# A change to a kernel

A Trainium2 kernel in raw Bass. Each change is traced through the code before it is run; then its result is given, and at the end why.

## The inputs

From the reference program:

~~~python
kernel_name = 'mk_conv_preact_d1_conv_nchw256_r4_735293'
_drawn_inputs = setup_inputs
def setup_inputs(seed: int=0):
    np.random.seed(seed)
    _w = jnp.asarray
    def _rec_inputs():
        import jax
        import jax.numpy as jnp
        _gk = jax.random.key(seed)
        x = -0.0002091 + 1 * jax.random.normal(jax.random.fold_in(_gk, 1), (32, 64, 56, 56), jnp.float32)
        return x
    x = _rec_inputs()
    def _L0_conv_setup():
        import jax, jax.numpy as jnp
        import numpy as np
        B, CIN, COUT, H, W, K, KH, KW = (32, 64, 64, 56, 56, 4, 3, 3)
        STRIDE, PAD = ((1, 1), [(1, 1), (1, 1)])
        key = jax.random.key(seed)
        ks = jax.random.split(key, 8)
        s_w = 1.0 / np.sqrt(CIN * KH * KW)
        return {'x': jax.random.normal(ks[0], (B, CIN, H, W), jnp.float32), 'weight': jax.random.normal(ks[1], (K, COUT, CIN, KH, KW), jnp.float32) * s_w, 'bias': jax.random.normal(ks[2], (K, COUT), jnp.float32) * s_w, 'fc1_w': jax.random.normal(ks[3], (K, CIN), jnp.float32) / np.sqrt(CIN), 'fc1_b': jax.random.normal(ks[4], (K,), jnp.float32) * 0.01, 'fc2_w': jax.random.normal(ks[5], (K, K), jnp.float32) / np.sqrt(K), 'fc2_b': jax.random.normal(ks[6], (K,), jnp.float32) * 0.01}
    _L0_conv_all = _L0_conv_setup()
    _L0_conv_in = {k: v for k, v in _L0_conv_all.items() if k in ('weight', 'bias', 'fc1_w', 'fc1_b', 'fc2_w', 'fc2_b')}
    del _L0_conv_all
    return {'x': x, 'L0_conv_weight': _L0_conv_in['weight'], 'L0_conv_bias': _L0_conv_in['bias'], 'L0_conv_fc1_w': _L0_conv_in['fc1_w'], 'L0_conv_fc1_b': _L0_conv_in['fc1_b'], 'L0_conv_fc2_w': _L0_conv_in['fc2_w'], 'L0_conv_fc2_b': _L0_conv_in['fc2_b']}
def setup_inputs(seed=0):
    import zlib
    import numpy as np
    out = dict(_drawn_inputs(seed))
    spreads = {}
    factors = {'L0_conv_bias': 3.014,
     'L0_conv_fc1_w': 8.0,
     'L0_conv_fc1_b': 8.0,
     'L0_conv_fc2_w': 8.0,
     'L0_conv_fc2_b': 8.0}
    for name, (base, spread) in spreads.items():
        noise = np.random.default_rng([zlib.crc32(name.encode()), seed]).standard_normal(out[name].shape)
        drawn = base * np.exp(spread * noise) if base else spread * noise
        out[name] = jnp.asarray(drawn.astype(out[name].dtype))
    for name, factor in factors.items():
        out[name] = (out[name] * factor).astype(out[name].dtype)
    return out
~~~

## The kernel

This version passes the check below.

~~~python
import concourse.bass as bass
from concourse import mybir
from concourse.alu_op_type import AluOpType as ALU
from contextlib import ExitStack
B, C, H, W, K, TAPS = 32, 64, 56, 56, 4, 9
PAIRS = B // 2
P = 2 * C
PIX = H * W
PW = W + 2
PAD = (H + 2) * PW
ROWS = 8
GROUPS = H // ROWS
GN = ROWS * W
SPLIT = PAD // 2
TOP = 4 * GN
TAP_ORDER = (0, 1, 2, 6, 8, 3, 4, 5, 7)
CENTRE = TAP_ORDER.index(4)
LO_TAPS = 5
XSCALE = 512.0
WLIMIT = 32000.0
EPS = 1e-5
FC1, BIAS, B1, FC2, B2 = 0, K, 2 * K, 3 * K, 3 * K + K * K
SMALL = B2 + K
TOP_BANKS = 3
EARLY_BANKS, LATE_BANKS = range(2), range(2, GROUPS)
W_SEM = 16 * 8
H_SEM = 16 * 4
L_SEM = 16 * 2
O_SEM = 16 * 2
def dynamic_conv(nc, x, w_t, small, out):
    fp32, fp16 = mybir.dt.float32, mybir.dt.float16
    ACT, AX = mybir.ActivationFunctionType, mybir.AxisListType
    x_d = x.rearrange("(p i) c h w -> p (i c) (h w)", i=2)
    out_d = out.rearrange("(p i) c h w -> p (i c) (h w)", i=2)
    ctx = ExitStack()
    with ctx:
        def sb(name, shape, dt=fp32):
            return ctx.enter_context(nc.sbuf_tensor(name, shape, dt))
        def sem(name):
            return ctx.enter_context(nc.semaphore(name))
        x_sb = [sb(f"x{i}", [P, PIX]) for i in range(2)]
        o_sb = [sb(f"o{i}", [P, PIX]) for i in range(2)]
        xh = sb("xh", [P, PAD], fp16)
        xl = sb("xl", [P, PAD], fp16)
        LOW, BELOW, RIGHT = range(3)
        mov = [[sb(f"mov{i}{m}", [P, 3, PAD], fp16) for m in range(2)] for i in range(2)]
        w_sb = sb("w_sb", [P, K, TAPS * C])
        mix = sb("mix", [P, TAPS * C])
        wh = sb("wh", [P, TAPS * C], fp16)
        wl = sb("wl", [P, TAPS * C], fp16)
        st_hi = [[sb(f"st_hi{i}{m}", [P, TAPS * C], fp16) for m in range(2)] for i in range(2)]
        st_lo = [[sb(f"st_lo{i}{m}", [P, LO_TAPS * C], fp16) for m in range(2)] for i in range(2)]
        small_sb = sb("small_sb", [P, SMALL])
        group = sb("group", [P, P])
        image = sb("image", [P, P])
        ones = sb("ones", [P, P])
        eye = sb("eye", [P, C])
        CONSTS = (EPS, -0.5, 1.5, XSCALE, -XSCALE)
        consts = sb("consts", [P, len(CONSTS)])
        warm = sb("warm", [P, 1])
        wpart = sb("wpart", [P, 1])
        wmax = sb("wmax", [P, 1])
        stats = sb("stats", [P, GROUPS, 6])
        mv = sb("mv", [P, 2])
        dev = sb("dev", [P, 1])
        dev2 = sb("dev2", [P, 1])
        gvar = sb("gvar", [P, 1])
        pooled = sb("pooled", [P, 1])
        noff = sb("noff", [P, 1])
        var = sb("var", [P, 1])
        root = sb("root", [P, 1])
        newton = sb("newton", [P, 4])
        rstd = sb("rstd", [P, 1])
        sums = sb("sums", [P, K + 1])
        hid = sb("hid", [P, K])
        prod = sb("prod", [P, K, K])
        logit = sb("logit", [P, K])
        logit_b = sb("logit_b", [P, K])
        nmax = sb("nmax", [P, 1])
        ex = sb("ex", [P, K])
        exsum = sb("exsum", [P, 1])
        rsum = sb("rsum", [P, 1])
        bprod = sb("bprod", [P, K])
        bsum = sb("bsum", [P, 1])
        wrange = sb("wrange", [P, 1])
        wrecip = sb("wrecip", [P, 1])
        gm = [sb(f"gm{i}", [P, 2]) for i in range(2)]
        att = [sb(f"att{i}", [P, K]) for i in range(2)]
        std = [sb(f"std{i}", [P, 1]) for i in range(2)]
        xsc = [sb(f"xsc{i}", [P, 1]) for i in range(2)]
        xof = [sb(f"xof{i}", [P, 1]) for i in range(2)]
        wsc = [sb(f"wsc{i}", [P, 1]) for i in range(2)]
        par = [sb(f"par{i}", [P, 2]) for i in range(2)]
        out_par = [sb(f"out_par{i}", [P, 2]) for i in range(2)]
        acc = [ctx.enter_context(nc.psum_tensor(f"acc{t}", [P, 512], fp32)) for t in range(GROUPS)]
        tiny = ctx.enter_context(nc.psum_tensor("tiny", [P, 512], fp32))
        s_const = sem("s_const")
        s_sel = sem("s_sel")
        s_warm = sem("s_warm")
        s_zero = sem("s_zero")
        s_wpart = sem("s_wpart")
        s_wmax = sem("s_wmax")
        x_top = [sem(f"x_top{i}") for i in range(2)]
        x_bot = [sem(f"x_bot{i}") for i in range(2)]
        dch = sem("dch")
        s_stats = sem("s_stats")
        s_mv = sem("s_mv")
        s_gm = sem("s_gm")
        s_gcopy = sem("s_gcopy")
        pch = sem("pch")
        s_norm = sem("s_norm")
        s_sums = sem("s_sums")
        s_fc1 = sem("s_fc1")
        s_logit = sem("s_logit")
        s_exp = sem("s_exp")
        s_par = sem("s_par")
        s_part = sem("s_part")
        s_mix = sem("s_mix")
        s_wh = sem("s_wh")
        s_wl = sem("s_wl")
        s_xn = sem("s_xn")
        s_xh = sem("s_xh")
        s_xl = sem("s_xl")
        s_same = sem("s_same")
        w_in = [sem(f"w_in{i}") for i in range(2)]
        h_in = [sem(f"h_in{i}") for i in range(2)]
        l_in = [sem(f"l_in{i}") for i in range(2)]
        same_top = sem("same_top")
        h_top = sem("h_top")
        l_top = sem("l_top")
        s_conv = sem("s_conv")
        s_outp = sem("s_outp")
        s_res = sem("s_res")
        stored = [sem(f"stored{i}") for i in range(2)]
        def const(value):
            n = CONSTS.index(value)
            return consts[:, n:n + 1]
        def plane(t):
            return t.rearrange("p (r c) -> p r c", c=PW)
        def inner(t, half):
            r0 = half * H // 2
            return plane(t)[:, 1 + r0:1 + r0 + H // 2, 1:1 + W]
        def rows_of(t, half):
            return t.rearrange("p (r c) -> p r c", c=W)[:, half * H // 2:(half + 1) * H // 2, :]
        halves = (slice(0, C), slice(C, P))
        block = ctx.enter_context(nc.Block())
        @block.sync
        def _(sp):
            def load(p, i):
                sp.dma_start(x_sb[i][:, 0:TOP], x_d[p, :, 0:TOP]).then_inc(x_top[i], 16)
                sp.dma_start(x_sb[i][:, TOP:PIX], x_d[p, :, TOP:PIX]).then_inc(x_bot[i], 16)
            def spread_high_weights(p, i):
                sp.wait_ge(s_wh, p + 1)
                for m in range(2):
                    for half in halves:
                        sp.dma_start(st_hi[i][m][half, :], wh[halves[m], :]).then_inc(w_in[i], 16)
            def spread_low_weights(p, i):
                sp.wait_ge(s_wl, p + 1)
                for m in range(2):
                    own, other = halves[m], halves[1 - m]
                    sp.dma_start(st_lo[i][m][own, :], wl[own, 0:LO_TAPS * C]).then_inc(w_in[i], 16)
                    sp.dma_start(st_lo[i][m][other, 0:(LO_TAPS - 1) * C],
                                 wl[own, LO_TAPS * C:TAPS * C]).then_inc(w_in[i], 16)
            def send_high(i, start, stop, signal):
                for kind, shift in ((BELOW, PW), (RIGHT, 1)):
                    for m in range(2):
                        own, other = halves[m], halves[1 - m]
                        first = max(start - shift, 0)
                        sp.dma_start(mov[i][m][other, kind, first:stop - shift],
                                     xh[own, first + shift:stop]).then_inc(signal, 16)
            def send_low(i, start, stop, signal):
                for m in range(2):
                    own, other = halves[m], halves[1 - m]
                    sp.dma_start(mov[i][m][other, LOW, start:stop], xl[own, start:stop]).then_inc(signal, 16)
            def spread_high(p, i, free):
                sp.wait_ge(s_xh, 2 * (p + 1))
                if free:
                    sp.wait_ge(s_conv, GROUPS * (p - 1))
                send_high(i, 0, PAD, h_in[i])
            def spread_low(p, i):
                sp.wait_ge(s_xl, 2 * (p + 1))
                send_low(i, 0, PAD, l_in[i])
            def store_top(p, i):
                sp.wait_ge(s_res, GROUPS * p + TOP // GN)
                sp.dma_start(out_d[p, :, 0:TOP], o_sb[i][:, 0:TOP]).then_inc(stored[i], 16)
            def store_bottom(p, i):
                sp.wait_ge(s_res, GROUPS * (p + 1))
                sp.dma_start(out_d[p, :, TOP:PIX], o_sb[i][:, TOP:PIX]).then_inc(stored[i], 16)
            def step(p, i, more, free=True):
                spread_high(p, i, free)
                spread_low(p, i)
                if more:
                    load(p + 2, i)
                spread_high_weights(p, i)
                spread_low_weights(p, i)
                store_top(p - 1, 1 - i)
                store_bottom(p - 1, 1 - i)
            sp.dma_start(x_sb[0][:, 0:TOP], x_d[0, :, 0:TOP]).then_inc(x_top[0], 16)
            sp.dma_start(x_sb[0][:, TOP:PIX], x_d[0, :, TOP:PIX]).then_inc(x_bot[0], 16)
            sp.dma_start(small_sb[:], small).then_inc(s_const, 16)
            for half in halves:
                sp.dma_start(w_sb[half, :, :], w_t).then_inc(s_const, 16)
            load(1, 1)
            sp.wait_ge(s_xh, 1)
            send_high(0, 0, SPLIT, h_top)
            sp.wait_ge(s_xh, 2)
            send_high(0, SPLIT, PAD, h_in[0])
            spread_high_weights(0, 0)
            sp.wait_ge(s_xl, 1)
            send_low(0, 0, SPLIT, l_top)
            spread_low_weights(0, 0)
            sp.wait_ge(s_xl, 2)
            send_low(0, SPLIT, PAD, l_in[0])
            load(2, 0)
            step(1, 1, True, free=False)
            with sp.Fori(1, PAIRS // 2 - 1) as q:
                step(2 * q, 0, True)
                step(2 * q + 1, 1, True)
            step(PAIRS - 2, 0, False)
            step(PAIRS - 1, 1, False)
            store_top(PAIRS - 1, 1)
            for t in range(TOP // GN, GROUPS):
                sp.wait_ge(s_res, GROUPS * (PAIRS - 1) + t + 1)
                bank = slice(t * GN, (t + 1) * GN)
                sp.dma_start(out_d[PAIRS - 1, :, bank], o_sb[1][:, bank]).then_inc(stored[1], 16)
            sp.wait_ge(stored[0], O_SEM * PAIRS // 2)
            sp.wait_ge(stored[1], O_SEM * PAIRS // 2 + 16 * (GROUPS - 1 - TOP // GN))
        @block.gpsimd
        def _(pool):
            nc.gpsimd.memset(group[:], 0.5)
            nc.gpsimd.memset(image[:], 1.0)
            nc.gpsimd.memset(ones[:], 1.0)
            nc.gpsimd.memset(eye[:], 0.0)
            for n, value in enumerate(CONSTS):
                last = nc.gpsimd.memset(consts[:, n:n + 1], value)
            last.then_inc(s_sel, 1)
            pool.wait_ge(s_sel, 1)
            pairs_of = group[:].rearrange("k (g j) -> k g j", j=2)
            nc.gpsimd.affine_select(out=pairs_of, in_=pairs_of, compare_op=ALU.is_ge, fill=0.0, base=0,
                                    pattern=[[-2, P // 2], [0, 2]], channel_multiplier=1).then_inc(s_sel, 1)
            pool.wait_ge(s_sel, 2)
            nc.gpsimd.affine_select(out=pairs_of, in_=pairs_of, compare_op=ALU.is_ge, fill=0.0, base=1,
                                    pattern=[[2, P // 2], [0, 2]], channel_multiplier=-1).then_inc(s_sel, 1)
            low = image[:, 0:C]
            nc.gpsimd.affine_select(out=low, in_=low, compare_op=ALU.is_ge, fill=0.0, base=C - 1,
                                    pattern=[[0, C]], channel_multiplier=-1)
            high = image[:, C:P]
            nc.gpsimd.affine_select(out=high, in_=high, compare_op=ALU.is_ge, fill=0.0, base=-C,
                                    pattern=[[0, C]], channel_multiplier=1)
            nc.gpsimd.affine_select(out=eye[:], in_=eye[:], compare_op=ALU.not_equal, fill=1.0, base=0,
                                    pattern=[[-1, C]], channel_multiplier=1).then_inc(s_sel, 1)
            pool.wait_ge(s_sel, 4)
            nc.gpsimd.affine_select(out=eye[:], in_=eye[:], compare_op=ALU.not_equal, fill=1.0, base=-C,
                                    pattern=[[-1, C]], channel_multiplier=1).then_inc(s_sel, 1)
            CHAIN = 12
            def link(n, ins):
                ins.then_inc(pch, 1)
                pool.wait_ge(pch, n)
            def group_stats(p, i):
                n = CHAIN * p
                tt = nc.gpsimd.tensor_tensor
                pool.wait_ge(s_gcopy, p + 1)
                link(n + 1, tt(dev[:], mv[:, 0:1], gm[i][:, 0:1], ALU.subtract))
                link(n + 2, tt(dev2[:], dev[:], dev[:], ALU.mult))
                link(n + 3, tt(gvar[:], dev2[:], gm[i][:, 1:2], ALU.add))
                link(n + 4, tt(var[:], gvar[:], const(EPS), ALU.add))
                link(n + 5, tt(root[:], var[:], const(-0.5), ALU.pow))
                link(n + 6, tt(newton[:, 0:1], root[:], root[:], ALU.mult))
                link(n + 7, tt(newton[:, 1:2], newton[:, 0:1], var[:], ALU.mult))
                link(n + 8, tt(newton[:, 2:3], newton[:, 1:2], const(-0.5), ALU.mult))
                link(n + 9, tt(newton[:, 3:4], newton[:, 2:3], const(1.5), ALU.add))
                link(n + 10, tt(rstd[:], root[:], newton[:, 3:4], ALU.mult))
                tt(std[i][:], var[:], rstd[:], ALU.mult)
                tt(sums[:, K:K + 1], var[:], rstd[:], ALU.mult)
                tt(xsc[i][:], rstd[:], const(XSCALE), ALU.mult)
                link(n + 11, tt(pooled[:], dev[:], rstd[:], ALU.mult))
                tt(sums[:, 0:K], small_sb[:, FC1:FC1 + K], pooled[:].to_broadcast([P, K]),
                   ALU.mult).then_inc(s_sums, 1)
                link(n + 12, tt(noff[:], gm[i][:, 0:1], const(-XSCALE), ALU.mult))
                tt(xof[i][:], noff[:], rstd[:], ALU.mult).then_inc(s_norm, 1)
            pool.wait_ge(s_const, 16 * 3)
            group_stats(0, 0)
            pool.wait_ge(s_wpart, 1)
            nc.gpsimd.partition_all_reduce(wmax[:], wpart[:], P, bass.bass_isa.ReduceOp.max).then_inc(s_wmax, 1)
            group_stats(1, 1)
            with pool.Fori(1, PAIRS // 2) as q:
                group_stats(2 * q, 0)
                group_stats(2 * q + 1, 1)
        @block.vector
        def _(dve):
            LINKS = 11
            def link(n, ins):
                ins.then_inc(dch, 1)
                dve.wait_ge(dch, n)
            def channel_stats(p, i, nth, banks=range(GROUPS)):
                for t in banks:
                    if t == 0:
                        dve.wait_ge(x_top[i], 16 * nth)
                    if t == TOP // GN:
                        dve.wait_ge(x_bot[i], 16 * nth)
                    last = nc.vector.bn_stats(stats[:, t, :], x_sb[i][:, t * GN:(t + 1) * GN])
                if t == GROUPS - 1:
                    last.then_inc(s_stats, 1)
                    dve.wait_ge(s_stats, p + 1)
            def channel_moments():
                nc.vector.bn_aggr(mv[:], stats[:]).then_inc(s_mv, 1)
            def logits(p, i, first=False):
                n = LINKS * p
                dve.wait_ge(s_fc1, p + 1)
                link(n + 1, nc.vector.tensor_tensor(hid[:], tiny[:, 2:2 + K], small_sb[:, B1:B1 + K], ALU.add))
                fc2 = small_sb[:, FC2:FC2 + K * K].rearrange("p (j k) -> p j k", k=K)
                link(n + 2, nc.vector.scalar_tensor_tensor(
                    out=prod[:], in0=hid[:].unsqueeze(1).to_broadcast([P, K, K]), scalar=0.0, in1=fc2,
                    op0=ALU.max, op1=ALU.mult))
                link(n + 3, nc.vector.tensor_reduce(logit[:], prod[:], AX.X, ALU.add))
                link(n + 4, nc.vector.tensor_tensor(logit_b[:], logit[:], small_sb[:, B2:B2 + K], ALU.add))
                nc.vector.tensor_reduce(nmax[:], logit_b[:], AX.X, ALU.max, negate=True).then_inc(s_logit, 1)
                if first:
                    dve.wait_ge(s_wmax, 1)
                link(n + 5, nc.vector.tensor_scalar(wrange[:], tiny[:, 2 + K:3 + K], wmax[:], None, ALU.add))
                link(n + 6, nc.vector.reciprocal(wrecip[:], wrange[:]))
                nc.vector.tensor_scalar(wsc[i][:], wrecip[:], WLIMIT, None, ALU.mult)
                nc.vector.tensor_scalar(par[i][:, 0:1], wrange[:], 1.0 / (WLIMIT * XSCALE), None, ALU.mult)
            def softmax(p, i):
                n = LINKS * p
                dve.wait_ge(s_exp, p + 1)
                link(n + 7, nc.vector.tensor_reduce(exsum[:], ex[:], AX.X, ALU.add))
                link(n + 8, nc.vector.reciprocal(rsum[:], exsum[:]))
                link(n + 9, nc.vector.tensor_scalar(att[i][:], ex[:], rsum[:], None, ALU.mult))
                link(n + 10, nc.vector.tensor_tensor(bprod[:], att[i][:], small_sb[:, BIAS:BIAS + K], ALU.mult))
                link(n + 11, nc.vector.tensor_reduce(bsum[:], bprod[:], AX.X, ALU.add))
                nc.vector.tensor_tensor(par[i][:, 1:2], bsum[:], gm[i][:, 0:1], ALU.add).then_inc(s_par, 1)
            def mixture(p, i):
                for k in range(K):
                    share = dict(out=mix[:], in0=w_sb[:, k, :])
                    if k == 0:
                        last = nc.vector.tensor_scalar(**share, scalar1=att[i][:, 0:1], scalar2=None, op0=ALU.mult)
                    else:
                        last = nc.vector.scalar_tensor_tensor(**share, scalar=att[i][:, k:k + 1], in1=mix[:],
                                                              op0=ALU.mult, op1=ALU.add)
                    last.then_inc(s_part, 1)
                    dve.wait_ge(s_part, K * p + k + 1)
                centre = mix[:, CENTRE * C:(CENTRE + 1) * C]
                nc.vector.scalar_tensor_tensor(out=centre, in0=eye[:], scalar=std[i][:], in1=centre,
                                               op0=ALU.mult, op1=ALU.add).then_inc(s_mix, 1)
            def low_weights(p, i, before):
                dve.wait_ge(s_wh, p + 1)
                if before is not None:
                    dve.wait_ge(w_in[1 - i], W_SEM * before)
                nc.vector.scalar_tensor_tensor(out=wl[:], in0=mix[:], scalar=wsc[i][:], in1=wh[:],
                                               op0=ALU.mult, op1=ALU.subtract).then_inc(s_wl, 1)
            def low_inputs(p, i, before, parts=range(2)):
                if before is not None:
                    dve.wait_ge(l_in[1 - i], L_SEM * before)
                for half in parts:
                    dve.wait_ge(s_xn, 2 * p + half + 1)
                    dve.wait_ge(s_xh, 2 * p + half + 1)
                    nc.vector.tensor_tensor(inner(xl, half), rows_of(x_sb[i], half),
                                            inner(xh, half), ALU.subtract).then_inc(s_xl, 1)
            def keep_params(p, i, free):
                dve.wait_ge(s_par, p + 1)
                if free:
                    dve.wait_ge(s_res, GROUPS * (p - 1))
                nc.vector.tensor_copy(out_par[i][:], par[i][:]).then_inc(s_outp, 1)
            def copy_high(p, i, kind, free, part=slice(0, PAD), signal=s_same):
                if free:
                    dve.wait_ge(s_conv, GROUPS * (p - 1))
                for m in range(2):
                    own = halves[m]
                    last = nc.vector.tensor_copy(mov[i][m][own, kind, part].bitcast(fp32),
                                                 xh[own, part].bitcast(fp32))
                last.then_inc(signal, 1)
            def step(p, i, nth, before, free=True, more=True):
                if more:
                    channel_stats(p + 1, 1 - i, nth)
                keep_params(p, i, free)
                if more:
                    channel_moments()
                mixture(p, i)
                low_inputs(p, i, before)
                copy_high(p, i, BELOW, free)
                low_weights(p, i, before)
                if more:
                    logits(p + 1, 1 - i)
                copy_high(p, i, RIGHT, free)
                copy_high(p, i, LOW, free)
                if more:
                    softmax(p + 1, 1 - i)
            nc.vector.memset(warm[:], 0.0).then_inc(s_warm, 1)
            nc.vector.memset(xh[:].bitcast(fp32), 0.0)
            nc.vector.memset(xl[:].bitcast(fp32), 0.0)
            for i in range(2):
                for m in range(2):
                    last = nc.vector.memset(st_lo[i][m][halves[1 - m], (LO_TAPS - 1) * C:LO_TAPS * C], 0.0)
            last.then_inc(s_zero, 1)
            channel_stats(0, 0, 1)
            channel_moments()
            dve.wait_ge(s_const, 16 * 3)
            nc.vector.tensor_reduce(wpart[:], w_sb[:], AX.XY, ALU.max,
                                    apply_absolute_value=True).then_inc(s_wpart, 1)
            dve.wait_ge(s_mv, 1)
            channel_stats(1, 1, 1, EARLY_BANKS)
            logits(0, 0, first=True)
            softmax(0, 0)
            mixture(0, 0)
            low_inputs(0, 0, None, (0,))
            low_weights(0, 0, None)
            for kind in (BELOW, RIGHT, LOW):
                copy_high(0, 0, kind, False, slice(0, SPLIT), same_top)
            low_inputs(0, 0, None, (1,))
            channel_stats(1, 1, 1, LATE_BANKS)
            keep_params(0, 0, False)
            channel_moments()
            logits(1, 1)
            softmax(1, 1)
            keep_params(1, 1, False)
            mixture(1, 1)
            dve.wait_ge(l_top, L_SEM)
            low_inputs(1, 1, 1)
            copy_high(1, 1, BELOW, False)
            low_weights(1, 1, 1)
            copy_high(1, 1, RIGHT, False)
            copy_high(1, 1, LOW, False)
            channel_stats(2, 0, 2)
            channel_moments()
            logits(2, 0)
            softmax(2, 0)
            with dve.Fori(1, PAIRS // 2 - 1) as q:
                step(2 * q, 0, q + 1, q)
                step(2 * q + 1, 1, q + 2, q + 1)
            step(PAIRS - 2, 0, PAIRS // 2, PAIRS // 2 - 1)
            step(PAIRS - 1, 1, None, PAIRS // 2, more=False)
        @block.scalar
        def _(act):
            def normalise(p, i, parts=range(2)):
                act.wait_ge(s_norm, p + 1)
                for half in parts:
                    v = rows_of(x_sb[i], half)
                    nc.scalar.activation(v, v, ACT.Identity, bias=xof[i][:], scale=xsc[i][:]).then_inc(s_xn, 1)
            def high_weights(p, i, before):
                act.wait_ge(s_mix, p + 1)
                if before is not None:
                    act.wait_ge(w_in[1 - i], W_SEM * before)
                nc.scalar.activation(wh[:], mix[:], ACT.Copy, scale=wsc[i][:]).then_inc(s_wh, 1)
            def high_inputs(p, i, before):
                if before is not None:
                    act.wait_ge(s_same, 3 * p)
                    act.wait_ge(h_in[1 - i], H_SEM * before)
                for half in range(2):
                    act.wait_ge(s_xn, 2 * p + half + 1)
                    nc.scalar.activation(inner(xh, half), rows_of(x_sb[i], half), ACT.Copy).then_inc(s_xh, 1)
            def high_from_x(i, half):
                act.wait_ge(s_norm, 1)
                nc.scalar.activation(inner(xh, half), rows_of(x_sb[i], half), ACT.Identity,
                                     bias=xof[i][:], scale=xsc[i][:]).then_inc(s_xh, 1)
            def copy_bottom():
                for kind in (BELOW, RIGHT, LOW):
                    for m in range(2):
                        own = halves[m]
                        last = nc.scalar.activation(mov[0][m][own, kind, SPLIT:PAD], xh[own, SPLIT:PAD], ACT.Copy)
                    last.then_inc(s_same, 1)
            def group_copy(p, i):
                act.wait_ge(s_gm, p + 1)
                nc.scalar.activation(gm[i][:], tiny[:, 0:2], ACT.Copy).then_inc(s_gcopy, 1)
            def exponentials(p):
                act.wait_ge(s_logit, p + 1)
                nc.scalar.activation(ex[:], logit_b[:], ACT.Exp, bias=nmax[:]).then_inc(s_exp, 1)
            def results(p, i, t, before):
                if t == 0:
                    act.wait_ge(s_outp, p + 1)
                    if before is not None:
                        act.wait_ge(stored[i], O_SEM * before)
                act.wait_ge(s_conv, GROUPS * p + t + 1)
                nc.scalar.activation(o_sb[i][:, t * GN:(t + 1) * GN], acc[t][:, 0:GN], ACT.Identity,
                                     bias=out_par[i][:, 1:2], scale=out_par[i][:, 0:1]).then_inc(s_res, 1)
            def step(p, i, before, res_before=None, more=True):
                def out(*banks):
                    for t in banks:
                        results(p - 1, 1 - i, t, res_before)
                out(0)
                if more:
                    group_copy(p + 1, 1 - i)
                high_weights(p, i, before)
                out(1, 2)
                if more:
                    normalise(p + 1, 1 - i)
                out(3)
                if more:
                    exponentials(p + 1)
                out(4, 5)
                if more:
                    high_inputs(p + 1, 1 - i, before + 1 if i == 0 else before)
                out(6)
            act.wait_ge(s_warm, 1)
            nc.scalar.activation(warm[:], warm[:], ACT.Exp)
            act.wait_ge(s_zero, 1)
            group_copy(0, 0)
            high_from_x(0, 0)
            exponentials(0)
            normalise(0, 0, (0,))
            high_from_x(0, 1)
            act.wait_ge(s_xh, 2)
            normalise(0, 0, (1,))
            high_weights(0, 0, None)
            copy_bottom()
            group_copy(1, 1)
            normalise(1, 1)
            exponentials(1)
            act.wait_ge(same_top, 3)
            act.wait_ge(h_top, H_SEM)
            high_inputs(1, 1, 1)
            for t in range(GROUPS):
                if t == TOP_BANKS:
                    high_weights(1, 1, 1)
                results(0, 0, t, None)
            group_copy(2, 0)
            normalise(2, 0)
            exponentials(2)
            high_inputs(2, 0, 1)
            step(2, 0, 1)
            with act.Fori(1, PAIRS // 2 - 1) as q:
                step(2 * q + 1, 1, q + 1, q)
                step(2 * q + 2, 0, q + 1, q)
            step(PAIRS - 1, 1, PAIRS // 2, PAIRS // 2 - 1, more=False)
            for t in range(GROUPS):
                results(PAIRS - 1, 1, t, PAIRS // 2 - 1)
        @block.tensor
        def _(pe):
            def group_means(p):
                pe.wait_ge(s_mv, p + 1)
                nc.tensor.matmul(tiny[:, 0:2], group[:], mv[:], start=True, stop=True).then_inc(s_gm, 1)
            def image_sums(p):
                pe.wait_ge(s_sums, p + 1)
                nc.tensor.matmul(tiny[:, 2:3 + K], image[:], sums[:], start=True, stop=True).then_inc(s_fc1, 1)
            def convolve(p, i, t, nth, free, top=False):
                if free:
                    pe.wait_ge(s_res, GROUPS * (p - 1) + t + 1)
                blocks = [(st_lo, n, BELOW, 0, n) for n in range(3)]
                blocks += [(st_lo, 3, RIGHT, 2, 0), (st_lo, 4, LOW, 2, 2)]
                blocks += [(st_hi, n, LOW, tap // 3, tap % 3) for n, tap in enumerate(TAP_ORDER)]
                for n, (st, slot, kind, kh, kw) in enumerate(blocks):
                    if t == 0 and kind != blocks[n - 1][2]:
                        ready = (BELOW, RIGHT, LOW).index(kind) + 1
                        if top:
                            pe.wait_ge(same_top, ready)
                        else:
                            pe.wait_ge(s_same, 3 * p + ready)
                        if kind == LOW:
                            pe.wait_ge(*((l_top, L_SEM) if top else (l_in[i], L_SEM * nth)))
                    for m in range(2):
                        r0 = t * ROWS + kh
                        last = nc.tensor.matmul(acc[t][halves[m], 0:GN], st[i][m][:, slot * C:(slot + 1) * C],
                                                plane(mov[i][m][:, kind, :])[:, r0:r0 + ROWS, kw:kw + W],
                                                start=n == 0, stop=n == len(blocks) - 1)
                last.then_inc(s_conv, 1)
            def step(p, i, nth, free=True, visits=((1, group_means, 2), (3, image_sums, 2))):
                pe.wait_ge(w_in[i], W_SEM * nth)
                pe.wait_ge(h_in[i], H_SEM * nth)
                for t in range(GROUPS):
                    convolve(p, i, t, nth, free)
                    for bank, sums_of, ahead in visits:
                        if t == bank:
                            sums_of(p + ahead)
            pe.wait_ge(s_sel, 5)
            group_means(0)
            image_sums(0)
            pe.wait_ge(w_in[0], W_SEM)
            pe.wait_ge(h_top, H_SEM)
            for t in range(TOP_BANKS):
                convolve(0, 0, t, 1, False, top=True)
                if t == 0:
                    group_means(1)
                if t == 2:
                    image_sums(1)
            pe.wait_ge(h_in[0], H_SEM)
            pe.wait_ge(l_in[0], L_SEM)
            pe.wait_ge(s_same, 3)
            for t in range(TOP_BANKS, GROUPS):
                convolve(0, 0, t, 1, False)
            step(1, 1, 1, visits=((0, group_means, 1), (2, image_sums, 1), (4, group_means, 2), (6, image_sums, 2)))
            with pe.Fori(1, PAIRS // 2 - 1) as q:
                step(2 * q, 0, q + 1)
                step(2 * q + 1, 1, q + 1)
            step(PAIRS - 2, 0, PAIRS // 2, visits=())
            step(PAIRS - 1, 1, PAIRS // 2, visits=())
def kernel(x, L0_conv_weight, L0_conv_bias, L0_conv_fc1_w, L0_conv_fc1_b, L0_conv_fc2_w, L0_conv_fc2_b):
    import numpy as np
    import concourse.bacc as bacc
    from concourse.bass_utils import run_bass_kernel_spmd
    w = np.asarray(L0_conv_weight).reshape(K, C, C, TAPS)[..., list(TAP_ORDER)]
    arrays = {
        "x": np.ascontiguousarray(x),
        "w_t": np.ascontiguousarray(w.transpose(2, 0, 3, 1).reshape(C, K, TAPS * C)),
        "small": np.ascontiguousarray(np.concatenate([
            np.tile(np.asarray(L0_conv_fc1_w).T, (2, 1)),
            np.tile(np.asarray(L0_conv_bias).T, (2, 1)),
            np.tile(np.asarray(L0_conv_fc1_b)[None], (P, 1)),
            np.tile(np.asarray(L0_conv_fc2_w).reshape(1, K * K), (P, 1)),
            np.tile(np.asarray(L0_conv_fc2_b)[None], (P, 1)),
        ], axis=1)),
    }
    nc = bacc.Bacc("TRN2", target_bir_lowering=False, num_devices=1)
    ins = [nc.dram_tensor(n, a.shape, mybir.dt.from_np(a.dtype), kind="ExternalInput").ap()
           for n, a in arrays.items()]
    out = nc.dram_tensor("out", (B, C, H, W), mybir.dt.float32, kind="ExternalOutput").ap()
    dynamic_conv(nc, *ins, out)
    r = run_bass_kernel_spmd(nc, [arrays], core_ids=[0])
    return r.results[0]["out"]
~~~

## The check

Each version is built for the chip and then run in the instruction-level simulator with its race detector on. The run must end, and the outputs must be finite and agree with the reference within bounds. A version can fail by a data race, a semaphore race, a deadlock, NaN or inf, wrong values, a read of memory that it has not written, or a refusal by the build. The simulator fills memory that was never written with NaN and refuses most reads of bytes that still belong to an earlier tile.

## Change 1, to the kernel above

~~~diff
--- before.py
+++ after.py
@@ -58,6 +58,7 @@
         CONSTS = (EPS, -0.5, 1.5, XSCALE, -XSCALE)
         consts = sb("consts", [P, len(CONSTS)])
         warm = sb("warm", [P, 1])
+        spare = sb("spare", [P, 1])
         wpart = sb("wpart", [P, 1])
         wmax = sb("wmax", [P, 1])
         stats = sb("stats", [P, GROUPS, 6])
@@ -125,9 +126,11 @@
         w_in = [sem(f"w_in{i}") for i in range(2)]
         h_in = [sem(f"h_in{i}") for i in range(2)]
         l_in = [sem(f"l_in{i}") for i in range(2)]
+        act_same = sem("act_same")
         same_top = sem("same_top")
         h_top = sem("h_top")
         l_top = sem("l_top")
+        s_own = sem("s_own")
         s_conv = sem("s_conv")
         s_outp = sem("s_outp")
         s_res = sem("s_res")
@@ -203,12 +206,14 @@
             load(1, 1)
             sp.wait_ge(s_xh, 1)
             send_high(0, 0, SPLIT, h_top)
-            sp.wait_ge(s_xh, 2)
-            send_high(0, SPLIT, PAD, h_in[0])
-            spread_high_weights(0, 0)
+            sp.wait_ge(s_wh, 1)
+            for m in range(2):
+                sp.dma_start(st_hi[0][m][halves[1 - m], :], wh[halves[m], :]).then_inc(w_in[0], 16)
             sp.wait_ge(s_xl, 1)
             send_low(0, 0, SPLIT, l_top)
             spread_low_weights(0, 0)
+            sp.wait_ge(s_xh, 2)
+            send_high(0, SPLIT, PAD, h_in[0])
             sp.wait_ge(s_xl, 2)
             send_low(0, SPLIT, PAD, l_in[0])
             load(2, 0)
@@ -282,6 +287,11 @@
             group_stats(0, 0)
             pool.wait_ge(s_wpart, 1)
             nc.gpsimd.partition_all_reduce(wmax[:], wpart[:], P, bass.bass_isa.ReduceOp.max).then_inc(s_wmax, 1)
+            pool.wait_ge(s_wh, 1)
+            for m in range(2):
+                nc.gpsimd.tensor_copy(st_hi[0][m][halves[m], :], wh[halves[m], :]).then_inc(s_own, 1)
+            pool.wait_ge(s_own, 2)
+            nc.gpsimd.memset(spare[:], 0.0).then_inc(w_in[0], 16 * 2)
             group_stats(1, 1)
             with pool.Fori(1, PAIRS // 2) as q:
                 group_stats(2 * q, 0)
@@ -292,7 +302,7 @@
             def link(n, ins):
                 ins.then_inc(dch, 1)
                 dve.wait_ge(dch, n)
-            def channel_stats(p, i, nth, banks=range(GROUPS)):
+            def channel_stats(i, nth, banks=range(GROUPS)):
                 for t in banks:
                     if t == 0:
                         dve.wait_ge(x_top[i], 16 * nth)
@@ -301,7 +311,6 @@
                     last = nc.vector.bn_stats(stats[:, t, :], x_sb[i][:, t * GN:(t + 1) * GN])
                 if t == GROUPS - 1:
                     last.then_inc(s_stats, 1)
-                    dve.wait_ge(s_stats, p + 1)
             def channel_moments():
                 nc.vector.bn_aggr(mv[:], stats[:]).then_inc(s_mv, 1)
             def logits(p, i, first=False):
@@ -362,17 +371,17 @@
                 if free:
                     dve.wait_ge(s_res, GROUPS * (p - 1))
                 nc.vector.tensor_copy(out_par[i][:], par[i][:]).then_inc(s_outp, 1)
-            def copy_high(p, i, kind, free, part=slice(0, PAD), signal=s_same):
+            def copy_high(p, i, kind, free, part=slice(0, PAD), signal=s_same, amount=1):
                 if free:
                     dve.wait_ge(s_conv, GROUPS * (p - 1))
                 for m in range(2):
                     own = halves[m]
                     last = nc.vector.tensor_copy(mov[i][m][own, kind, part].bitcast(fp32),
                                                  xh[own, part].bitcast(fp32))
-                last.then_inc(signal, 1)
-            def step(p, i, nth, before, free=True, more=True):
-                if more:
-                    channel_stats(p + 1, 1 - i, nth)
+                last.then_inc(signal, amount)
+            def step(p, i, before, nth=None, free=True, more=True):
+                if more:
+                    dve.wait_ge(s_stats, p + 2)
                 keep_params(p, i, free)
                 if more:
                     channel_moments()
@@ -386,6 +395,8 @@
                 copy_high(p, i, LOW, free)
                 if more:
                     softmax(p + 1, 1 - i)
+                if nth is not None:
+                    channel_stats(i, nth)
             nc.vector.memset(warm[:], 0.0).then_inc(s_warm, 1)
             nc.vector.memset(xh[:].bitcast(fp32), 0.0)
             nc.vector.memset(xl[:].bitcast(fp32), 0.0)
@@ -393,24 +404,28 @@
                 for m in range(2):
                     last = nc.vector.memset(st_lo[i][m][halves[1 - m], (LO_TAPS - 1) * C:LO_TAPS * C], 0.0)
             last.then_inc(s_zero, 1)
-            channel_stats(0, 0, 1)
+            channel_stats(0, 1)
+            dve.wait_ge(s_stats, 1)
             channel_moments()
             dve.wait_ge(s_const, 16 * 3)
             nc.vector.tensor_reduce(wpart[:], w_sb[:], AX.XY, ALU.max,
                                     apply_absolute_value=True).then_inc(s_wpart, 1)
             dve.wait_ge(s_mv, 1)
-            channel_stats(1, 1, 1, EARLY_BANKS)
+            channel_stats(1, 1, EARLY_BANKS)
             logits(0, 0, first=True)
             softmax(0, 0)
             mixture(0, 0)
             low_inputs(0, 0, None, (0,))
             low_weights(0, 0, None)
-            for kind in (BELOW, RIGHT, LOW):
+            for kind in (BELOW, RIGHT):
                 copy_high(0, 0, kind, False, slice(0, SPLIT), same_top)
-            low_inputs(0, 0, None, (1,))
-            channel_stats(1, 1, 1, LATE_BANKS)
+            channel_stats(1, 1, LATE_BANKS)
+            dve.wait_ge(s_stats, 2)
             keep_params(0, 0, False)
             channel_moments()
+            low_inputs(0, 0, None, (1,))
+            for kind in (BELOW, RIGHT, LOW):
+                copy_high(0, 0, kind, False, slice(SPLIT, PAD))
             logits(1, 1)
             softmax(1, 1)
             keep_params(1, 1, False)
@@ -419,17 +434,19 @@
             low_inputs(1, 1, 1)
             copy_high(1, 1, BELOW, False)
             low_weights(1, 1, 1)
-            copy_high(1, 1, RIGHT, False)
-            copy_high(1, 1, LOW, False)
-            channel_stats(2, 0, 2)
+            copy_high(1, 1, RIGHT, False, amount=2)
+            channel_stats(0, 2)
+            dve.wait_ge(s_stats, 3)
             channel_moments()
+            dve.wait_ge(s_mv, 3)
+            channel_stats(1, 2)
             logits(2, 0)
             softmax(2, 0)
             with dve.Fori(1, PAIRS // 2 - 1) as q:
-                step(2 * q, 0, q + 1, q)
-                step(2 * q + 1, 1, q + 2, q + 1)
-            step(PAIRS - 2, 0, PAIRS // 2, PAIRS // 2 - 1)
-            step(PAIRS - 1, 1, None, PAIRS // 2, more=False)
+                step(2 * q, 0, q, q + 2)
+                step(2 * q + 1, 1, q + 1, q + 2)
+            step(PAIRS - 2, 0, PAIRS // 2 - 1)
+            step(PAIRS - 1, 1, PAIRS // 2, more=False)
         @block.scalar
         def _(act):
             def normalise(p, i, parts=range(2)):
@@ -453,12 +470,12 @@
                 act.wait_ge(s_norm, 1)
                 nc.scalar.activation(inner(xh, half), rows_of(x_sb[i], half), ACT.Identity,
                                      bias=xof[i][:], scale=xsc[i][:]).then_inc(s_xh, 1)
-            def copy_bottom():
-                for kind in (BELOW, RIGHT, LOW):
-                    for m in range(2):
-                        own = halves[m]
-                        last = nc.scalar.activation(mov[0][m][own, kind, SPLIT:PAD], xh[own, SPLIT:PAD], ACT.Copy)
-                    last.then_inc(s_same, 1)
+            def copy_high(i, part):
+                act.wait_ge(s_xh, 2 * (i + 1))
+                for m in range(2):
+                    own = halves[m]
+                    last = nc.scalar.activation(mov[i][m][own, LOW, part], xh[own, part], ACT.Copy)
+                last.then_inc(act_same, 1)
             def group_copy(p, i):
                 act.wait_ge(s_gm, p + 1)
                 nc.scalar.activation(gm[i][:], tiny[:, 0:2], ACT.Copy).then_inc(s_gcopy, 1)
@@ -502,16 +519,18 @@
             act.wait_ge(s_xh, 2)
             normalise(0, 0, (1,))
             high_weights(0, 0, None)
-            copy_bottom()
+            copy_high(0, slice(0, SPLIT))
             group_copy(1, 1)
             normalise(1, 1)
             exponentials(1)
-            act.wait_ge(same_top, 3)
+            act.wait_ge(same_top, 2)
+            act.wait_ge(act_same, 1)
             act.wait_ge(h_top, H_SEM)
             high_inputs(1, 1, 1)
-            for t in range(GROUPS):
-                if t == TOP_BANKS:
-                    high_weights(1, 1, 1)
+            results(0, 0, 0, None)
+            high_weights(1, 1, 1)
+            copy_high(1, slice(0, PAD))
+            for t in range(1, GROUPS):
                 results(0, 0, t, None)
             group_copy(2, 0)
             normalise(2, 0)
@@ -542,7 +561,7 @@
                     if t == 0 and kind != blocks[n - 1][2]:
                         ready = (BELOW, RIGHT, LOW).index(kind) + 1
                         if top:
-                            pe.wait_ge(same_top, ready)
+                            pe.wait_ge(*((act_same, 1) if kind == LOW else (same_top, ready)))
                         else:
                             pe.wait_ge(s_same, 3 * p + ready)
                         if kind == LOW:
@@ -564,19 +583,19 @@
             pe.wait_ge(s_sel, 5)
             group_means(0)
             image_sums(0)
+            group_means(1)
             pe.wait_ge(w_in[0], W_SEM)
             pe.wait_ge(h_top, H_SEM)
             for t in range(TOP_BANKS):
                 convolve(0, 0, t, 1, False, top=True)
                 if t == 0:
-                    group_means(1)
-                if t == 2:
                     image_sums(1)
             pe.wait_ge(h_in[0], H_SEM)
             pe.wait_ge(l_in[0], L_SEM)
             pe.wait_ge(s_same, 3)
             for t in range(TOP_BANKS, GROUPS):
                 convolve(0, 0, t, 1, False)
+            pe.wait_ge(act_same, 2)
             step(1, 1, 1, visits=((0, group_means, 1), (2, image_sums, 1), (4, group_means, 2), (6, image_sums, 2)))
             with pe.Fori(1, PAIRS // 2 - 1) as q:
                 step(2 * q, 0, q + 1)
~~~

### Trace

1. Hunks in order.
- New `spare` [P,1]; new semaphores `act_same` and `s_own`.
- Sync prologue: only the two cross-half `st_hi[0]` DMAs remain, and the bottom `send_high` moves after the low weights.
- Pool: copies `wh` into the own halves of `st_hi[0]`, then `memset(spare)` adds 32 to `w_in[0]`.
- Vector: `channel_stats` loses its closing wait and its `p`; `copy_high` gains `amount`; `step` takes `before`, `nth`, and does its statistics last, for pair p+2.
- Vector prologue: the bottom `mov[0]` copies move here from Scalar; the LOW copies of the top of pair 0 and of pair 1 leave.
- Scalar: `copy_high(i, part)` writes `mov[i]` LOW; `high_weights(1, 1, 1)` moves after bank 0.
- Tensor: `group_means(1)` before the first convolution, `image_sums(1)` after bank 0, new waits on `act_same`.

2. `w_in[0]` total. Pair 0 gives two cross DMAs (32), four low DMAs (64) and the Pool memset (32): 128 = `W_SEM`. No subset reaches 128, so `pe.wait_ge(w_in[0], W_SEM)` needs every one. Pair 2's increments cannot come early: they sit behind `s_wh` 3, whose `high_weights(2,0,1)` waits `w_in[1]` 128, and `high_weights(1,1,1)` had waited `w_in[0]` 128. The memset follows `pool.wait_ge(s_own, 2)`, so both copies are complete before the 32 is added; this is the semaphore wait the Trainium skill's GPSIMD page asks for between the Q7 cores.

3. Bytes of `st_hi[0]`. Pool fills `halves[m]` from `wh[halves[m]]`; DMA fills `halves[1 - m]` from `wh[halves[m]]`. Together these are the four old transfers. Both sides of each Pool copy are SBUF fp16 on the same partitions, which is legal. Can `wh` be overwritten while Pool reads it? Its next writer waits `w_in[0]` 128, which includes Pool's 32.

4. Does Pool's new `wait_ge(s_wh, 1)` stall something it feeds? `s_wh` 1 needs `s_mix` 1, needing `s_wmax` (already issued by Pool), `s_fc1` 1 and `s_exp` 1. None needs `group_stats(1, 1)`.

5. Sync order: `s_xh` 1, `s_wh` 1, `s_xl` 1, `s_wl` 1, `s_xh` 2, `s_xl` 2. Scalar issues `high_from_x(0, 1)` and both normalisations before `high_weights(0)`, with no need of `h_in`. Vector reaches `low_weights(0)` with no DMA wait. `h_in[0]` still receives four DMAs, 64. No cycle appears.

6. Pair 0 copies. `SPLIT` = 1682 = 29·58; top banks 0 to 2 read rows up to 25, inside rows 0 to 28. BELOW and RIGHT tops give `same_top` 2. LOW top comes from Scalar, after `s_xh` 2, with `act_same` 1, and Tensor waits `(act_same, 1) if kind == LOW`. Bottoms: Vector runs three `copy_high(..., slice(SPLIT, PAD))` after `low_inputs(...,(1,))`, which waited `s_xh` 2; `s_same` becomes 3. The fp32 bitcast starts at byte 3364, divisible by 4, over an even count. Tensor waits `s_same` 3 before bank 3.

7. Who may still read `xh` when `high_inputs(1, 1, 1)` rewrites it? Vector tops (`same_top` 2), Vector bottoms (`s_same` 3), Scalar LOW (`act_same` 1), DMAs (`h_top`, `h_in[0]`). All five are waited on.

8. Pair 1: BELOW makes `s_same` 4, RIGHT with `amount=2` makes 6. Tensor's waits at 4, 5, 6 are all met; 6 no longer says LOW is written, but `pe.wait_ge(act_same, 2)` stands before `step(1, ...)`. Scalar's `copy_high(1, ...)` waits `s_xh` 4. Could `high_inputs(2, 0, 1)` overwrite `xh` beneath that Scalar read? Between them is `group_copy(2, 0)`, waiting `s_gm` 3; Tensor issues that matmul inside `step(1)`, after `act_same` 2. Semaphores order it. Later rewrites of `mov[0]` and `mov[1]` LOW wait `s_conv` 7 and 14, after Tensor's own `act_same` waits.

9. Scalar's early `high_weights(1,1,1)`: needs `s_mix` 2, hence `s_fc1` 2 from `image_sums(1)` after bank 0, and `exponentials(1)`, issued earlier. `results(0,0,0)` needs `s_conv` 1 and `s_outp` 1; Vector's `keep_params(0)` precedes. No dependence on banks 1 to 6.

10. Bank `tiny`. The Trainium skill's PSUM page makes same-bank access by two engines an error even on disjoint columns. `group_means(1)` waits `s_mv` 2; that `bn_aggr` follows `logits(0)`, whose reads of `tiny` are closed by links 1 and 5. `group_copy(0)` finished before `s_gcopy` 1, which led to `s_fc1` 1. `image_sums(1)` waits `s_sums` 2, which follows `s_gcopy` 2. `group_means(2)` waits `s_mv` 3, after `logits(1)`; `group_means(3)` waits `s_mv` 4, after `logits(2)`. No overlap.

11. `s_mv` 2 before the first convolution: Vector reaches it needing `x_bot[1]` 16, `s_par` 1 and Scalar's exponentials, nothing from the convolution. Tensor does not block itself.

12. Statistics, first trips. Pair 2: `channel_stats(0, 2)`, wait `s_stats` 3, `bn_aggr`, `dve.wait_ge(s_mv, 3)`, then pair 3 overwrites `stats`, so the aggregate has read first. `channel_stats(1, 2)` needs `load(3, 1)`; Sync issues it after `s_xh` 4 and `s_xl` 4, both produced earlier. Is `stats` free for pair 2? The second `bn_aggr` gave `s_mv` 2, and `logits(1)` waited `s_fc1` 2 downstream of it.
Step(2): wait `s_stats` 4, aggregate pair 3, and at the end pair 4 with `x_top[0]` 48, the third load into `x_sb[0]`. The overwrite of `stats` is downstream of `logits(3)`, hence of `s_mv` 4.

13. Middle and last trips. At p=6, q=3, `nth` 5: loads 0,2,4,6,8, correct. At p=13, q=6, `nth` 8: pair 15 is the eighth load. Step(14) waits `s_stats` 16 and adds none; step(15) has `more=False`. `before` is 7 and 8 there, as before.

14. Deadlock in the loop: step(p)'s end waits for `load(p+2)`, which Sync issues after `spread_low(p)`. That needs `s_xl` from this step's earlier `low_inputs`, `s_conv` 7(p−1), and before it `store_bottom(p-2)`, served by Scalar's step(p−1). PE's pair p−2 needs `image_sums(p)`, fed from Vector step(p−1). All lie behind Vector's position.

15. `mv`: the second `bn_aggr` overwrites it after `s_fc1` 1, so Tensor and Pool have read pair 0; later ones follow `logits` likewise. `x_sb[0]` is reloaded after `s_xl` 2, implying `s_xn` 2 and both statistics reads. Space grows by one small tile.

16. Weighing. No missing order or unmet wait was found. The riskiest access is Scalar's LOW copy of pair 1, closed by `pe.wait_ge(act_same, 2)`; next is the engine increment of 32 on a DMA semaphore, whose total closes at 128. On a builder limit for engine increments above 1, the Trainium skill gives only the rule that compute semaphores step by 1, leaving some doubt. The forecast is a pass.

Verdict before the run: it passes the check (chance of passing: 86 in 100).

### Result

The version passed the check.

## Why change 1 passed

A near version failed with a data race:

~~~text
RaceCondition: Serialization hazard (Pool instruction with Q7 core 0 reading SBUF partitions 64-79 then Pool instruction with Q7 core 4 reading SBUF partitions 64-79): the earlier instruction is Pool instruction #41 and engine Pool is only synchronized with Pool instructions through #39 when the current instruction issues; two Q7 cores both reading, or both writing, the same 16 SBUF partitions at the same time can corrupt data and hang the Pool engine (seen on trn2 hardware). Make the Pool engine wait for the earlier instruction's completion before it issues the current one.
Earlier instruction:
[cut]
~~~

From that version to this one (the hunks that bear on the fault; 7 others are left out):

~~~diff
--- before.py
+++ after.py
@@ -59,4 +59,5 @@
         consts = sb("consts", [P, len(CONSTS)])
         warm = sb("warm", [P, 1])
+        spare = sb("spare", [P, 1])
         wpart = sb("wpart", [P, 1])
         wmax = sb("wmax", [P, 1])
@@ -126,8 +127,9 @@
         h_in = [sem(f"h_in{i}") for i in range(2)]
         l_in = [sem(f"l_in{i}") for i in range(2)]
+        act_same = sem("act_same")
         same_top = sem("same_top")
-        act_top = sem("act_top")
         h_top = sem("h_top")
         l_top = sem("l_top")
+        s_own = sem("s_own")
         s_conv = sem("s_conv")
         s_outp = sem("s_outp")
@@ -288,5 +290,7 @@
             pool.wait_ge(s_wh, 1)
             for m in range(2):
-                nc.gpsimd.tensor_copy(st_hi[0][m][halves[m], :], wh[halves[m], :]).then_inc(w_in[0], 16)
+                nc.gpsimd.tensor_copy(st_hi[0][m][halves[m], :], wh[halves[m], :]).then_inc(s_own, 1)
+            pool.wait_ge(s_own, 2)
+            nc.gpsimd.memset(spare[:], 0.0).then_inc(w_in[0], 16 * 2)
             group_stats(1, 1)
             with pool.Fori(1, PAIRS // 2) as q:
~~~

The easiest place to break is Pool's new pair of copies into `st_hi[0]`. The second, with `halves[1]`, starts at partition 64. Its Q7 cores are counted from there, so core 0 reads `wh` on partitions 64-79. The next full-height instruction starts at partition 0, so its core 4 serves those same partitions.

In the near version both copies incremented `w_in[0]` directly and `group_stats(1, 1)` followed. Its only entry wait, `pool.wait_ge(s_gcopy, p + 1)`, comes from Scalar's `group_copy` and does not cover Pool's copies. The message stops there: core 0 then core 4 reading partitions 64-79, with Pool synchronized only through #39. Likely #41 is the second copy and the later instruction the first subtract of `group_stats(1, 1)`; the text is cut and names neither.

This version makes both copies signal `s_own` and holds Pool at `pool.wait_ge(s_own, 2)`, so both are complete before the next Pool instruction. `memset(spare[:], 0.0)` then supplies the 32 that `w_in[0]` still needs, keeping 32 + 64 + 32 = 128. It starts at partition 0, as `group_stats` does, so the core map no longer shifts.

The GPSIMD page warns of the read-after-write case.

The trace in hindsight. Step 2 decided it by naming `pool.wait_ge(s_own, 2)`, but for a different reason. Its words "this is the semaphore wait the Trainium skill's GPSIMD page asks for between the Q7 cores" are false: that page's case is a read of what another core wrote, while `memset(spare)` reads nothing and `group_stats` does not read the copied bytes. The hazard is two reads of partitions 64-79, by core 0 then core 4. Step 3 checked the partitions but not the cores.

Step 5's words "Vector reaches `low_weights(0)` with no DMA wait" are false as written: Vector first waits for `x_top`, `x_bot[0]` and `s_const`. Sync issues those loads before its first wait, so the step's conclusion that no cycle appears stands. Step 7 omits the `low_inputs` subtracts, which also read `xh`; they precede the later Vector increments it lists. Step 16 ranked the LOW copy riskiest; the near run points to Pool.

The result settles step 16's doubt for build and simulator: engine increments of 32 and 2 are accepted. It settles nothing for the chip.

To carry over. When a change adds a Pool compute instruction whose operand starts at a partition other than 0, recount its Q7 cores from that start and look for a completion wait before the next Pool instruction that serves the same 16 partitions with another core, even when both only read.
